# A change to a kernel

A Trainium2 kernel in Tile for eight cores. Each change is traced through the code before it is run; then its result is given, and at the end why.

## The inputs

From the reference program:

~~~python
kernel_name = 'mk_seq_preln_d1_jaxref_r8_150055'
~~~

The reference program's inputs, by name, type and shape, before any split over the cores:

~~~text
L0_attn_x: bfloat16 [16, 256, 128]
L0_attn_w_q: bfloat16 [128, 1024]
L0_attn_w_k: bfloat16 [128, 1024]
L0_attn_w_v: bfloat16 [128, 2048]
L0_attn_w_a: bfloat16 [128, 16]
L0_attn_w_b: bfloat16 [128, 16]
L0_attn_w_g: bfloat16 [128, 2048]
L0_attn_w_out: bfloat16 [2048, 128]
L0_attn_A_log: bfloat16 [16]
L0_attn_dt_bias: bfloat16 [16]
L0_attn_conv_q: bfloat16 [1024, 4]
L0_attn_conv_k: bfloat16 [1024, 4]
L0_attn_conv_v: bfloat16 [2048, 4]
L0_attn_norm_w: bfloat16 [128]
L0_ffn_gate_w: bfloat16 [8, 128]
L0_ffn_wg: bfloat16 [8, 128, 176]
L0_ffn_wu: bfloat16 [8, 128, 176]
L0_ffn_wd: bfloat16 [8, 176, 128]
L0_ffn_swg: bfloat16 [128, 352]
L0_ffn_swu: bfloat16 [128, 352]
L0_ffn_swd: bfloat16 [352, 128]
~~~

## The kernel

This version passes the check below. Parts that the changes do not touch are left out, as marked.

~~~python
import numpy as np
import ml_dtypes
import concourse.bass as bass
import concourse.tile as tile
from concourse import mybir
BF = mybir.dt.bfloat16
F32 = mybir.dt.float32
AF = mybir.ActivationFunctionType
OP = mybir.AluOpType
AX = mybir.AxisListType
DUMP = None
def input_shard_spec():
    return {"L0_attn_x": (("core_a", "core_b", "hbm"), None, None)}
def _consts():
    t = np.arange(128)
    same = (t[:, None] // 64) == (t[None, :] // 64)
    lo = t % 64
    i64 = np.arange(64)
    i32 = np.arange(32)
    q = t // 32
    parts = {}
    parts["ident"] = np.eye(128)
# ... lines 23 to 35 left out
    def lvl(b):
        rr, cc = r[:, None], i32[None, :]
        return (rr // (2 * b) == cc // (2 * b)) & ((rr // b) % 2 == 0) & ((cc // b) % 2 == 1)
# ... lines 39 to 47 left out
    return np.concatenate(cols, 1).astype(ml_dtypes.bfloat16), offs
def bc(ap, axis, n):
    a = ap.unsqueeze(axis)
    s = list(a.shape)
    s[axis] = n
    return a.broadcast_to(s)
def kernel(tc, ins, outs):
    body(tc, ins, outs)
def body(tc, ins, outs, single=False):
    nc = tc.nc
    V, S, P, T = nc.vector, nc.scalar, nc.gpsimd, nc.tensor
    x = ins["L0_attn_x"]
    out = outs[0]
    def dump(name, ap, shape, dt=F32):
        if single and DUMP is not None:
            DUMP(name, ap, shape, dt)
    nosync = mybir.DependencyInfo(mybir.DependencyClass.NoSync, mybir.DependencyReason.DATA)
    ph = {"load": None, "insts": []}
    def act_phase(name):
        ld = S.preload_act_table_set(name)
        for i in ph["insts"]:
            tc.add_manual_dep(ld.ins, i.ins.name, nosync, reason="act table phase")
        ph["load"], ph["insts"] = ld, [ld]
    def act(**kw):
        i = S.activation(**kw)
        tc.add_manual_dep(i.ins, ph["load"].ins.name, nosync, reason="act table phase")
        ph["insts"].append(i)
        return i
    from contextlib import ExitStack
    with ExitStack() as es:
        cp = es.enter_context(tc.tile_pool(name="const", bufs=1))
# ... lines 79 to 81 left out
        zp = esw.enter_context(tc.tile_pool(name="zero", bufs=1))
        wp2 = esw.enter_context(tc.tile_pool(name="work2", bufs=2))
        wp1 = esw.enter_context(tc.tile_pool(name="work1", bufs=1))
        _ctr = [0]
        def nm(pfx):
            _ctr[0] += 1
            return "%s_%d" % (pfx, _ctr[0])
        def ps2(shape, dt=F32):
            return pp2.tile(shape, dt, name=nm("p2"), tag="p2")
        def ps1(shape, dt=F32):
            return pp1.tile(shape, dt, name=nm("p1"), tag="p1")
        def w2(shape, dt, tag):
            return wp2.tile(shape, dt, name=nm(tag), tag=tag)
        def w1(shape, dt, tag):
            return wp1.tile(shape, dt, name=nm(tag), tag=tag)
        cur = [cp]
        def ct(shape, dt=BF, name=None):
            name = name or nm("c")
            return cur[0].tile(shape, dt, name=name, tag=name)
        es2 = ExitStack()
        ep = es2.enter_context(tc.tile_pool(name="early", bufs=1))
        ep2 = es2.enter_context(tc.tile_pool(name="early2", bufs=2))
        ep3 = es2.enter_context(tc.tile_pool(name="early3", bufs=3))
        def et(shape, dt, name):
            return ep.tile(shape, dt, name=name, tag=name)
        def e2(shape, dt, tag):
            return ep2.tile(shape, dt, name=nm(tag), tag=tag)
# ... lines 109 to 118 left out
        def C(k):
            o, n = offs[k]
            return cst[:, o:o + n]
# ... lines 122 to 133 left out
        for m2 in range(4):
            cq = ep3.tile([128, 2, 256, 4], BF, name=nm("cq"), tag="cq")
            for kq, k_ in enumerate("kq"):
                nc.sync.dma_start(out=cq[:, kq].rearrange("p c j -> p (c j)"), in_=convf[k_][m2 * 1024:(m2 + 1) * 1024].partition_broadcast(128))
            cqs.append(cq)
# ... lines 139 to 142 left out
        cvs = []
        for nb in range(4):
            cv = ep3.tile([128, 512, 4], BF, name=nm("cq"), tag="cq")
            nc.sync.dma_start(out=cv[:].rearrange("p c j -> p (c j)"), in_=convf["v"][nb * 2048:(nb + 1) * 2048].partition_broadcast(128))
            cvs.append(cv)
        zb = zp.tile([128, 2, 5, 16, 128], BF, name="zb", tag="zb")
        for s_ in range(2):
            for k_ in range(5):
                P.memset(zb[:, s_, k_].rearrange("p a b -> p (a b)").bitcast(F32), 0.0)
        epsln = ct([128, 1], F32, "epsln")
        V.memset(epsln[:], 1e-5)
        epsl2 = ct([128, 1], F32, "epsl2")
        V.memset(epsl2[:], 1e-6)
        act_phase("natural_log_exp_and_others")
        def layernorm(src, nme, cis):
            n = len(cis)
            mv = ct([128, n, 2], F32, "mv" + nme)
            for k_, ci in enumerate(cis):
                st = w2([128, 6], F32, "st")
                V.bn_stats(out=st[:], in_=src[:, ci, :])
                V.bn_aggr(out=mv[:, k_, :], in_=st[:])
            rs = ct([128, n], F32, "rs" + nme)
            lt = ct([128, n], F32, "lt" + nme)
            act(out=lt[:], in_=mv[:, :, 1], func=AF.Ln, bias=epsln[:])
            act(out=rs[:], in_=lt[:], func=AF.Exp, scale=-0.5)
            xn = ct([128, n, 128], BF, "xn" + nme)
            pt = ps1([128, n, 2, 64], BF)
            for k_, ci in enumerate(cis):
                V.tensor_scalar(out=xn[:, k_, :], in0=src[:, ci, :], scalar1=mv[:, k_, 0:1], scalar2=rs[:, k_:k_ + 1], op0=OP.subtract, op1=OP.mult)
                T.transpose(out=pt[:, k_].rearrange("p a b -> p (a b)"), in_=xn[:, k_, :], identity=C("ident"))
            return pt
        xTc = et([128, 8, 67], BF, "xTc")
        pt = layernorm(xs, "a", [0, 1, 2, 3])
        xT4 = xTc[:].rearrange("p (c h) t -> p c h t", h=2)
        V.memset(xTc[:, 0:2, 0:3], 0.0)
        V.tensor_copy(out=xT4[:, :, :, 3:67], in_=pt[:])
        for hf in range(2):
            V.tensor_copy(out=xT4[:, 1:4, hf, 0:3], in_=pt[:, 0:3, 1 - hf, 61:64])
        xj = et([128, 4, 8, 64], BF, "xj")
        for j in (3, 0, 1, 2):
            V.tensor_copy(out=xj[:, j], in_=xTc[:, :, j:j + 64])
        def xl(j, ci):
            return xj[:, j, 2 * ci:2 * ci + 2, :].rearrange("p a t -> p (a t)")
        pab = ps1([128, 4, 32])
        for ci in range(4):
            T.matmul(out=pab[:, ci, :], lhsT=xl(3, ci), rhs=wab[:], start=True, stop=True)
        dtf = ct([128, 16], F32, "dtf")
        V.tensor_copy(out=dtf[:], in_=dtb[:])
        Aex = ct([128, 16], F32, "Aex")
        act(out=Aex[:], in_=alog[:], func=AF.Exp)
        z = ct([128, 4, 16], F32, "z")
        V.tensor_tensor(out=z[:], in0=pab[:, :, 0:16], in1=bc(dtf[:], 1, 4), op=OP.add)
        az = ct([128, 4, 16], F32, "az")
        V.scalar_tensor_tensor(out=az[:], in0=z[:], scalar=-1.0, in1=z[:], op0=OP.mult, op1=OP.max)
        ez = ct([128, 4, 16], F32, "ez")
        act(out=ez[:], in_=az[:], func=AF.Exp, scale=-1.0)
        u = ct([128, 4, 16], F32, "u")
        V.tensor_scalar(out=u[:], in0=ez[:], scalar1=1.0, scalar2=None, op0=OP.add)
        lu = ct([128, 4, 16], F32, "lu")
        act(out=lu[:], in_=u[:], func=AF.Ln)
        nb_ = ct([128, 4, 16], F32, "nb_")
        V.tensor_scalar(out=nb_[:], in0=pab[:, :, 16:32], scalar1=-1.0, scalar2=80.0, op0=OP.mult, op1=OP.min)
        eb = ct([128, 4, 16], F32, "eb")
        act(out=eb[:], in_=nb_[:], func=AF.Exp)
        d0 = ct([128, 4, 16], F32, "d0")
        V.tensor_scalar(out=d0[:], in0=u[:], scalar1=1.0, scalar2=None, op0=OP.subtract)
        q0 = ct([128, 4, 16], F32, "q0")
        V.tensor_scalar(out=q0[:], in0=d0[:], scalar1=0.0, scalar2=None, op0=OP.is_equal)
        V.tensor_tensor(out=d0[:], in0=d0[:], in1=q0[:], op=OP.add)
        V.reciprocal(out=d0[:], in_=d0[:])
        V.tensor_tensor(out=lu[:], in0=lu[:], in1=q0[:], op=OP.add)
        V.tensor_tensor(out=lu[:], in0=lu[:], in1=d0[:], op=OP.mult)
        V.tensor_tensor(out=lu[:], in0=lu[:], in1=ez[:], op=OP.mult)
        V.scalar_tensor_tensor(out=lu[:], in0=z[:], scalar=0.0, in1=lu[:], op0=OP.max, op1=OP.add)
        g = ct([128, 4, 16], F32, "g")
        V.scalar_tensor_tensor(out=g[:], in0=lu[:], scalar=-1.0, in1=bc(Aex[:], 1, 4), op0=OP.mult, op1=OP.mult)
        ghl = ct([128, 2, 4, 16], BF, "ghl")
        V.tensor_copy(out=ghl[:, 0], in_=g[:])
        V.tensor_tensor(out=ghl[:, 1], in0=g[:], in1=ghl[:, 0], op=OP.subtract)
        beta = ct([128, 4, 16], F32, "beta")
        V.tensor_scalar(out=eb[:], in0=eb[:], scalar1=0.5, scalar2=0.5, op0=OP.mult, op1=OP.add)
        V.reciprocal(out=beta[:], in_=eb[:])
        Vt = ct([128, 4, 2048], BF, "Vt")
        Rs = []
        for ci in range(4):
            R = []
            for hl in range(2):
                r_ = Vt[:, ci, hl * 1024:(hl + 1) * 1024].rearrange("p (h i) -> p h i", i=64)
                (V if (ci, hl) in ((0, 1), (1, 1), (2, 1)) else P).tensor_tensor(out=r_, in0=bc(C("triC"), 1, 16), in1=bc(ghl[:, hl, ci, :], 2, 64), op=OP.mult)
                R.append(r_)
            Rs.append(R)
        act_phase("silu_and_others")
        qkT = ct([128, 8, 2, 8, 64], BF, "qkT")
        pn = ep_pn = pp1.tile([128, 4, 8, 2, 2], F32, name="pn", tag="p1")
        for mt in range(8):
            wj = ep3.tile([128, 4, 2, 128], BF, name=nm("wj"), tag="wj")
            V.tensor_tensor(out=wj[:], in0=bc(wqk[:, :, mt * 128:(mt + 1) * 128], 1, 4), in1=cqs[mt // 2][:, :, (mt % 2) * 128:(mt % 2) * 128 + 128, :].rearrange("p k c j -> p j k c"), op=OP.mult)
            pq = ps2([128, 2, 512])
            for kq in range(2):
                for j in range(4):
                    T.matmul(out=pq[:, kq], lhsT=wj[:, j, kq, :], rhs=xj[:, j], start=(j == 0), stop=(j == 3))
            act(out=qkT[:, mt].rearrange("p a s t -> p (a s t)"), in_=pq[:].rearrange("p a t -> p (a t)"), func=AF.Silu)
            sq = ep.tile([128, 2, 8, 64], BF, name=nm("sq"), tag="sq")
            V.tensor_tensor(out=sq[:], in0=qkT[:, mt], in1=qkT[:, mt], op=OP.mult)
            for ci in range(4):
                for kq in range(2):
                    T.matmul(out=pn[:, ci, mt, kq, :], lhsT=sq[:, kq, 2 * ci:2 * ci + 2, :].rearrange("p a t -> p (a t)"), rhs=cst[:, offs["half0"][0]:offs["half0"][0] + 256:128], start=True, stop=True)
        pG = ps1([128, 4, 64])
        for k_, (nme, nn) in enumerate((("inclU", 0), ("strict2", 1), ("half0", 2), ("half1", 3))):
# ... lines 252 to 256 left out
        ES = ct([128, 2, 4, 8], F32, "ES")
# ... lines 258 to 267 left out
        V.tensor_tensor(out=gam[:], in0=rk[:, 0], in1=rk[:, 0], op=OP.mult)
        gamn = ct([128, 4, 16], F32, "gamn")
        V.scalar_tensor_tensor(out=gamn[:], in0=gam[:], scalar=-1.0, in1=beta[:], op0=OP.mult, op1=OP.mult)
        V.tensor_tensor(out=gam[:], in0=gam[:], in1=beta[:], op=OP.mult)
        nre = ct([128, 4, 16], F32, "nre")
        V.scalar_tensor_tensor(out=nre[:], in0=rk[:, 0], scalar=-1.0, in1=eGt[:, 0], op0=OP.mult, op1=OP.mult)
        ev1 = ct([128, 1], F32, "ev1")
        V.tensor_copy(out=ev1[:], in_=C("even1"))
        rkie = ct([128, 4, 16], F32, "rkie")
        V.tensor_scalar(out=rkie[:], in0=rki[:], scalar1=ev1[:], scalar2=None, op0=OP.mult)
        sqs = ct([128, 4, 16], F32, "sqs")
        V.tensor_scalar(out=sqs[:], in0=rk[:, 1], scalar1=0.125, scalar2=None, op0=OP.mult)
        s2 = ct([128, 4, 16], F32, "s2")
        V.scalar_tensor_tensor(out=s2[:], in0=sqs[:], scalar=1.0 / 128, in1=sqs[:], op0=OP.mult, op1=OP.mult)
        D = ct([128, 4, 16, 64], BF, "D")
        EG = ct([128, 4, 2, 8, 64], BF, "EG")
        def decay(ci):
            R = Rs[ci]
            pd = ps2([128, 2, 8, 64])
            for hh in range(2):
                for hl in range(2):
                    T.matmul(out=pd[:, hh], lhsT=C("strict2"), rhs=R[hl][:, hh * 8:(hh + 1) * 8, :], start=(hl == 0), stop=False)
                T.matmul(out=pd[:, hh], lhsT=C("ident"), rhs=bc(C("negm"), 1, 8), start=False, stop=True)
            act(out=D[:, ci], in_=pd[:].rearrange("p a b i -> p (a b) i"), func=AF.Exp)
            if ci > 0:
                pe = ps2([128, 2, 8, 64])
                for hl in range(2):
                    for par in range(2):
                        for hf in range(2):
                            rows = slice(hf * 64, hf * 64 + 64)
                            T.matmul(out=pe[par * 64:(par + 1) * 64, hf], lhsT=C("half%d" % hf)[rows, 0:64], rhs=R[hl][rows, par::2, :], start=(hl == 0), stop=(hl == 1))
                act(out=EG[:, ci], in_=pe[:], func=AF.Exp)
        for ci in range(4):
            decay(ci)
        I = C("ident")
        WT, Kd = {}, {}
        def bd4(dst, src, off):
            for q in range(4):
                rows = slice(q * 32, q * 32 + 32)
                o = off(q)
                if q % 2:
                    S.copy(out=dst[rows, :, q * 32:q * 32 + 32], in_=src[rows, :, o:o + 32])
                else:
                    P.tensor_copy(out=dst[rows, :, q * 32:q * 32 + 32], in_=src[rows, :, o:o + 32])
        ST = {}
        recdone = set()
        def front(ci):
            T64 = w2([128, 16, 64], BF, "T64")
            V.tensor_tensor(out=T64[:], in0=D[:, ci], in1=bc(C("strictm"), 1, 16), op=OP.mult)
            P.tensor_tensor(out=T64[:], in0=T64[:], in1=bc(gamn[:, ci], 2, 64), op=OP.mult)
            Pc = w2([128, 16, 64], BF, "Pc")
            pk = ps1([128, 16, 64], BF)
            for mt in range(8):
                T.transpose(out=pk[:, 2 * mt:2 * mt + 2, :].rearrange("p a b -> p (a b)"), in_=qkT[:, mt, 0, 2 * ci:2 * ci + 2, :].rearrange("p a b -> p (a b)"), identity=I)
            kT = w1([128, 16, 64], BF, "kT")
            S.copy(out=kT[:], in_=pk[:])
            yield
            for hg in range(2):
                pkq = ps2([128, 2, 4, 2, 64])
                for m4 in range(4):
                    for par in range(2):
                        for hf in range(2):
                            mt = hg * 4 + m4
                            pr_ = slice(par * 64, par * 64 + 64)
                            T.matmul(out=pkq[hf * 64:hf * 64 + 64, par, m4], lhsT=qkT[pr_, mt, 0, 2 * ci + hf, :], rhs=qkT[pr_, mt, :, 2 * ci + hf, :], start=True, stop=True)
                hs = slice(hg * 8, hg * 8 + 8)
                V.tensor_tensor(out=T64[:, hs].rearrange("p (m r) i -> p r m i", r=2), in0=pkq[:, :, :, 0, :], in1=T64[:, hs].rearrange("p (m r) i -> p r m i", r=2), op=OP.mult)
                V.tensor_tensor(out=Pc[:, hs].rearrange("p (m r) i -> p r m i", r=2), in0=pkq[:, :, :, 1, :], in1=D[:, ci, hs].rearrange("p (m r) i -> p r m i", r=2), op=OP.mult)
                yield
            TT = w2([128, 16, 64], BF, "TT")
            V.transpose(out=TT[:].rearrange("p h i -> p (h i)"), in_=T64[:].rearrange("p h i -> p (h i)"))
            Kt = None
            if ci > 0:
                Kt = w2([128, 16, 64], BF, "Kt")
                P.tensor_tensor(out=Kt[:], in0=kT[:], in1=bc(nre[:, ci], 2, 64), op=OP.mult)
                for hf in range(2):
                    V.tensor_tensor(out=EG[:, ci, hf], in0=qkT[:, :, 1, 2 * ci + hf, :], in1=EG[:, ci, hf], op=OP.mult)
            if ci < 3:
                Kd[ci] = w2([128, 16, 64], BF, "Kd")
                P.tensor_tensor(out=Kd[ci][:], in0=kT[:], in1=bc(eGt[:, 1, ci], 2, 64), op=OP.mult)
            ST[ci] = (Pc, TT, Kt)
            yield
        def back(ci):
# ... lines 351 to 356 left out
            F = None
            for rnd in range(3):
# ... lines 359 to 362 left out
                F = w2([128, 16, 32], BF, "F")
# ... lines 364 to 367 left out
            def set_FT(F):
                FT = w2([128, 16, 32], BF, "FT")
                V.transpose(out=FT[:].rearrange("p h i -> p (h i)"), in_=F[:].rearrange("p h i -> p (h i)"))
                bd4(FTb, FT, lambda q: 0)
            for b in (4, 8, 16):
# ... lines 373 to 377 left out
                U = w2([128, 16, 32], BF, "U")
# ... lines 379 to 383 left out
                F = w2([128, 16, 32], BF, "F")
# ... lines 385 to 391 left out
            U = w2([128, 16, 32], BF, "U")
# ... lines 393 to 402 left out
            YV = w2([128, 16, 64], BF, "YV")
            V.tensor_tensor(out=YV[:, :, 0:32], in0=F[:], in1=bc(rkie[:, ci], 2, 32), op=OP.mult)
            V.tensor_tensor(out=YV[:, :, 32:64], in0=pf[:], in1=bc(rki[:, ci], 2, 32), op=OP.mult)
            for hf in range(2):
                rows = slice(hf * 64, hf * 64 + 64)
                P.tensor_copy(out=YVb[rows, :, hf * 64:hf * 64 + 64], in_=YV[rows])
            yield
            if ci > 0:
                pw = ps2([128, 2, 8, 64])
                for mt in range(8):
                    for par in range(2):
                        for hf in range(2):
                            rows = slice(hf * 64, hf * 64 + 64)
                            T.matmul(out=pw[par * 64:par * 64 + 64, hf, mt], lhsT=Kt[rows, 2 * mt + par, :], rhs=YV[rows, 2 * mt + par, :], start=True, stop=True)
                WT[ci] = w2([128, 2, 8, 64], BF, "WT")
                S.copy(out=WT[ci][:], in_=pw[:])
                yield
        SG = ct([128, 4, 2048], BF, "SG")
        def vg():
            act_phase("silu_and_others")
            for nb in range(4):
                cs = slice(nb * 512, nb * 512 + 512)
                wj = e2([128, 4, 512], BF, "wvj")
                for j2 in range(2):
                    V.tensor_tensor(out=wj[:, 2 * j2:2 * j2 + 2], in0=bc(wv[:, cs], 1, 2), in1=cvs[nb][:, :, 2 * j2:2 * j2 + 2].rearrange("p c j -> p j c"), op=OP.mult)
                for cp_ in range(2):
                    pv = ps2([128, 2, 512])
                    for k_ in range(2):
                        for j in range(4):
                            T.matmul(out=pv[:, k_], lhsT=xl(j, cp_ * 2 + k_), rhs=wj[:, j], start=(j == 0), stop=(j == 3))
                    act(out=Vt[:, 2 * cp_:2 * cp_ + 2, cs], in_=pv[:], func=AF.Silu)
                    pg = ps2([128, 2, 512])
                    for k_ in range(2):
                        T.matmul(out=pg[:, k_], lhsT=xl(3, cp_ * 2 + k_), rhs=wg_[:, cs], start=True, stop=True)
                    act(out=SG[:, 2 * cp_:2 * cp_ + 2, cs], in_=pg[:], func=AF.Silu)
                    yield
        x1 = ct([128, 4, 128], F32, "x1")
        Sst = [None, None]
        pools = {}
        def lw1(shape, dt, tag):
            return pools["l1"].tile(shape, dt, name=nm(tag), tag=tag)
        def l2(shape, dt, tag):
            return pools["l2"].tile(shape, dt, name=nm(tag), tag=tag)
        def rec(ci):
            s_ = ci % 2
            PTb, YVb = zb[:, s_, 3], zb[:, s_, 4]
            dl = l2([128, 16, 128], BF, "dl")
            y = SG[:, ci].rearrange("p (h d) -> p h d", d=128)
            oss = l2([128, 16], F32, "oss")
            for hg in range(2):
                hs = slice(hg * 8, hg * 8 + 8)
                pdl = ps2([128, 2, 4, 128])
                for m4 in range(4):
                    for par in range(2):
                        h = hg * 8 + m4 * 2 + par
                        T.matmul(out=pdl[:, par, m4], lhsT=YVb[:, h], rhs=Vt[:, ci, h * 128:(h + 1) * 128], start=(m4 == 0), stop=(ci == 0), skip_group_check=True)
                if ci > 0:
                    for m4 in range(4):
                        for par in range(2):
                            for hf in range(2):
                                b = hf ^ (ci & 1)
                                pr_ = slice(par * 64, par * 64 + 64)
                                T.matmul(out=pdl[hf * 64:hf * 64 + 64, par, m4], lhsT=WT[ci][pr_, hf, hg * 4 + m4, :], rhs=Sst[b][pr_, hg * 4 + m4, :], start=False, stop=True, skip_group_check=True)
                V.tensor_tensor(out=dl[:, hs].rearrange("p (m r) d -> p r m d", r=2), in0=pdl[:], in1=bc(gam[:, ci, hs].rearrange("p (m r) -> p r m", r=2), 3, 128), op=OP.mult)
                yield
            Sold = list(Sst)
            if ci < 3:
                for b in range(2):
                    hf = b ^ (ci & 1)
                    rows = slice(hf * 64, hf * 64 + 64)
                    pS = ps2([128, 8, 128])
                    for mt in range(8):
                        for par in range(2):
                            T.matmul(out=pS[par * 64:par * 64 + 64, mt], lhsT=Kd[ci][rows, 2 * mt + par, :], rhs=dl[rows, 2 * mt + par, :], start=True, stop=True)
                    Sn = l2([128, 8, 128], BF, "S%d" % b)
                    if ci == 0:
                        S.copy(out=Sn[:], in_=pS[:])
                    else:
                        sm = lw1([128, 8, 128], BF, "sm")
                        P.tensor_tensor(out=sm[:], in0=Sold[b][:], in1=bc(ES[:, hf, ci, :], 2, 128), op=OP.mult)
                        V.tensor_tensor(out=Sn[:], in0=pS[:], in1=sm[:], op=OP.add)
                    Sst[b] = Sn
                    yield
            yT = lw1([128, 16, 2, 64], BF, "yT")
            for hg in range(2):
                hs = slice(hg * 8, hg * 8 + 8)
                po = ps2([128, 2, 4, 128])
                for m4 in range(4):
                    for par in range(2):
                        h = hg * 8 + m4 * 2 + par
                        T.matmul(out=po[:, par, m4], lhsT=PTb[:, h], rhs=dl[:, h], start=(m4 == 0), stop=(ci == 0), skip_group_check=True)
                if ci > 0:
                    for m4 in range(4):
                        for par in range(2):
                            for hf in range(2):
                                b = hf ^ (ci & 1)
                                pr_ = slice(par * 64, par * 64 + 64)
                                T.matmul(out=po[hf * 64:hf * 64 + 64, par, m4], lhsT=EG[pr_, ci, hf, hg * 4 + m4, :], rhs=Sold[b][pr_, hg * 4 + m4, :], start=False, stop=True, skip_group_check=True)
                V.tensor_tensor(out=y[:, hs].rearrange("p (m r) d -> p r m d", r=2), in0=po[:], in1=y[:, hs].rearrange("p (m r) d -> p r m d", r=2), op=OP.mult)
                for par in range(2):
                    for m4 in range(4):
                        h = hg * 8 + m4 * 2 + par
                        scr = l2([128, 128], BF, "scr")
                        S.activation(out=scr[:], in_=po[:, par, m4], func=AF.Square, accum_out=oss[:, h:h + 1])
                yield
                fac = l2([128, 8], F32, "fac")
                V.tensor_tensor(out=fac[:], in0=oss[:, hs], in1=s2[:, ci, hs], op=OP.mult)
                act(out=fac[:], in_=fac[:], func=AF.Ln, bias=epsln[:])
                act(out=fac[:], in_=fac[:], func=AF.Exp, scale=-0.5)
                V.tensor_tensor(out=fac[:], in0=fac[:], in1=sqs[:, ci, hs], op=OP.mult)
                dg = l2([128, 8, 64], BF, "dg")
                P.tensor_tensor(out=dg[:], in0=bc(C("id64"), 1, 8), in1=bc(fac[:], 2, 64), op=OP.mult)
                pyT = ps2([128, 2, 8, 64])
                for hl in range(8):
                    for hf in range(2):
                        rows = slice(hf * 64, hf * 64 + 64)
                        T.matmul(out=pyT[:, hf, hl], lhsT=y[rows, hg * 8 + hl], rhs=dg[rows, hl], start=True, stop=True)
                S.copy(out=yT[:, hs].rearrange("p h f t -> p f h t"), in_=pyT[:])
                yield
            pa = ps1([128, 128])
            for h in range(16):
                T.matmul(out=pa[:], lhsT=yT[:, h].rearrange("p f t -> p (f t)"), rhs=wo[:, h], start=(h == 0), stop=(h == 15))
            V.tensor_tensor(out=x1[:, ci], in0=pa[:], in1=xs[:, ci], op=OP.add)
            recdone.add(ci)
        def run(*gens):
            gens = list(gens)
            while gens:
                for g_ in list(gens):
                    try:
                        next(g_)
                    except StopIteration:
                        gens.remove(g_)
        def seq(*gens):
            for g_ in gens:
                yield from g_
        vg_ = vg()
        def take(g_, n):
            for _ in range(n):
                next(g_, None)
                yield
        run(front(0), front(1), take(vg_, 3))
        b01 = [back(0), back(1)]
        run(*[take(g_, 7) for g_ in b01], take(vg_, 5))
        run(*b01, seq(front(2), front(3)))
        es2.close()
        lp1 = es.enter_context(tc.tile_pool(name="late1", bufs=1, reuse_waits="tile"))
        pools["l1"] = lp1
        pools["l2"] = es.enter_context(tc.tile_pool(name="late2", bufs=2, reuse_waits="tile"))
        cur[0] = lp1
        wo = lp1.tile([128, 16, 128], BF, name="wo", tag="wo")
        nc.sync.dma_start(out=wo[:], in_=ins["L0_attn_w_out"][:, :].rearrange("(h p) d -> p h d", p=128))
        nw = lp1.tile([128, 1], BF, name="nw", tag="nw")
        nc.sync.dma_start(out=nw[:], in_=ins["L0_attn_norm_w"][:].unsqueeze(1))
        nwf = lp1.tile([128, 1], F32, name="nwf", tag="nwf")
        V.tensor_copy(out=nwf[:], in_=nw[:])
        V.tensor_scalar(out=wo[:], in0=wo[:], scalar1=nwf[:], scalar2=None, op0=OP.mult)
        gw = ct([128, 8], BF, "gw")
        nc.sync.dma_start(out=gw[:], in_=ins["L0_ffn_gate_w"][:, :].rearrange("e d -> d e"), allow_slow_non_contiguous=True)
        fA, fR = {}, {}
        for nme, key in (("g", "L0_ffn_wg"), ("u", "L0_ffn_wu")):
# ... lines 563 to 578 left out
        swd = ct([128, 3, 128], BF, "swd")
        nc.sync.dma_start(out=swg[:], in_=ins["L0_ffn_swg"][:, :])
        nc.sync.dma_start(out=swu[:], in_=ins["L0_ffn_swu"][:, :])
        sd = ins["L0_ffn_swd"]
        nc.sync.dma_start(out=swd[:, 0:2, :], in_=sd[0:256, :].rearrange("(a p) d -> p a d", p=128))
        nc.sync.dma_start(out=swd[0:96, 2, :], in_=sd[256:352, :])
        act_phase("natural_log_exp_and_others")
        fin = ct([128, 4, 128], BF, "fin")
        FF = {}
        def ln2_gate(hb):
            cis = [2 * hb, 2 * hb + 1]
            pt2 = layernorm(x1, "b%d" % hb, cis)
            x2T = lp1.tile([128, 2, 128], BF, name=nm("x2T"), tag="x2T")
            V.tensor_copy(out=x2T[:], in_=pt2[:].rearrange("p c a b -> p c (a b)"))
            plg = ps1([128, 2, 8])
            for k_ in range(2):
                T.matmul(out=plg[:, k_], lhsT=x2T[:, k_], rhs=gw[:], start=True, stop=True)
            lg = l2([128, 2, 8], F32, "lg")
            V.tensor_copy(out=lg[:], in_=plg[:])
            m8 = l2([128, 2, 8], F32, "m8")
            for k_ in range(2):
                V.max(out=m8[:, k_], in_=lg[:, k_])
            msk = l2([128, 2, 8], F32, "msk")
            V.tensor_tensor(out=msk[:], in0=lg[:], in1=m8[:, :, 1:2].broadcast_to([128, 2, 8]), op=OP.is_ge)
            V.tensor_tensor(out=lg[:], in0=lg[:], in1=m8[:, :, 0:1].broadcast_to([128, 2, 8]), op=OP.subtract)
            act(out=lg[:], in_=lg[:], func=AF.Exp)
            Zs = l2([128, 2, 2], F32, "Zs")
            V.tensor_reduce(out=Zs[:, :, 0], in_=lg[:], axis=AX.X, op=OP.add)
            V.tensor_tensor(out=lg[:], in0=lg[:], in1=msk[:], op=OP.mult)
            V.tensor_reduce(out=Zs[:, :, 1], in_=lg[:], axis=AX.X, op=OP.add)
            V.scalar_tensor_tensor(out=Zs[:, :, 1], in0=Zs[:, :, 0], scalar=1e-20, in1=Zs[:, :, 1], op0=OP.mult, op1=OP.add)
            V.reciprocal(out=Zs[:, :, 1], in_=Zs[:, :, 1])
            wgt = l2([128, 2, 8], F32, "wgt")
            V.tensor_tensor(out=wgt[:], in0=lg[:], in1=Zs[:, :, 1:2].broadcast_to([128, 2, 8]), op=OP.mult)
            FF[hb] = (x2T, wgt)
        def ffn(hb):
            x2T, wgt = FF[hb]
            x2f = x2T[:].rearrange("p c t -> p (c t)")
            def glu(lg_, lu_, M, name):
                ph_ = ps1([128, 2, 256])
                T.matmul(out=ph_[:M, 0], lhsT=lg_, rhs=x2f, start=True, stop=True)
                T.matmul(out=ph_[:M, 1], lhsT=lu_, rhs=x2f, start=True, stop=True)
                sg = l2([128, 256], BF, "sg")
                act(out=sg[:M], in_=ph_[:M, 0], func=AF.Silu)
                hh = lp1.tile([128, 256], BF, name=nm(name), tag=name)
                V.tensor_tensor(out=hh[:M], in0=ph_[:M, 1], in1=sg[:M], op=OP.mult)
                return hh
            hS, hA, hR = [], [], []
            for e in range(8):
                hA.append(glu(fA["g"][:, e], fA["u"][:, e], 128, "hA%d" % e))
                yield
            for e in range(4):
                hR.append(glu(fR["g"][:, e].rearrange("p a b -> p (a b)"), fR["u"][:, e].rearrange("p a b -> p (a b)"), 128, "hR%d" % e))
                yield
            for k_ in range(3):
                M = 128 if k_ < 2 else 96
                hS.append(glu(swg[:, k_ * 128:k_ * 128 + M], swu[:, k_ * 128:k_ * 128 + M], M, "hS%d" % k_))
                yield
            for k2 in range(2):
                ci = 2 * hb + k2
                ts_ = slice(k2 * 128, k2 * 128 + 128)
                pe2 = ps2([128, 8, 128])
                for e in range(8):
                    T.matmul(out=pe2[:, e], lhsT=hA[e][:, ts_], rhs=fdA[:, e], start=True, stop=False)
                    T.matmul(out=pe2[:, e], lhsT=hR[e // 2][:, ts_], rhs=fdR[:, e], start=False, stop=True)
                mw = lw1([128, 8, 128], BF, "sm")
                V.tensor_tensor(out=mw[:], in0=pe2[:], in1=bc(wgt[:, k2], 2, 128), op=OP.mult)
                yield
                psh = ps1([128, 128])
                for k_ in range(3):
                    M = 128 if k_ < 2 else 96
                    T.matmul(out=psh[:], lhsT=hS[k_][:M, ts_], rhs=swd[:M, k_], start=(k_ == 0), stop=False)
                for e in range(8):
                    T.matmul(out=psh[:], lhsT=I, rhs=mw[:, e], start=False, stop=(e == 7))
                V.tensor_tensor(out=fin[:, ci], in0=psh[:], in1=x1[:, ci], op=OP.add)
                yield
        run(seq(rec(0), rec(1)), back(2), back(3))
        ln2_gate(0)
        run(rec(2))
        act_phase("silu_and_others")
        f0 = ffn(0)
        for _ in range(6):
            next(f0)
        run(f0)
        act_phase("natural_log_exp_and_others")
        run(rec(3))
        ln2_gate(1)
        act_phase("silu_and_others")
        run(ffn(1))
        def store(ci, every, nr):
            for hf in range(2):
                b = hf ^ (ci & 1)
                dst = out[b:(2 * nr if nr > 1 else b + 1):2, ci * 64:(ci + 1) * 64, :].rearrange("r p d -> p r d")
                nc.sync.dma_start(out=dst, in_=every[hf * 64:(hf + 1) * 64])
        if single:
            for ci in range(4):
                store(ci, fin[:, ci].unsqueeze(1), 1)
        else:
            qf = qkT[:].rearrange("p a b c d -> p (a b c d)")
            evs = [qf[:, k_ * 2048:(k_ + 1) * 2048].rearrange("p (r f) -> p r f", r=8) for k_ in range(2)]
# ... lines 679 to 687 left out
~~~

## The check

Each version is built for the chip and then run in the instruction-level simulator with its race detector on. The run must end, and the outputs must be finite and agree with the reference within bounds. A version can fail by a data race, a semaphore race, a deadlock, NaN or inf, wrong values, a read of memory that it has not written, or a refusal by the build. The simulator fills memory that was never written with NaN and refuses most reads of bytes that still belong to an earlier tile. Tile gives a tile its slot at its first write; tiles of one tag take their slots in the order in which the code first writes them, while other ready work may be reordered; a deadlock over slots is found when the kernel is built. The race detector takes semaphore waits and drains, with what follows from them, as order. Queue order serves between TensorE's matmuls and transposes, except in the row-tile case below; on another engine it does not order a compute instruction's write after an earlier compute instruction's read, whatever the distance. It also counts as data races, when nothing orders them, two engines on one PSUM bank and 32-partition quadrant, reads included; two matmuls from different row tiles of one tiling mode into one bank and quadrant; and two Pool instructions in which different Q7 cores both read or both write the same 16 partitions, the cores being counted from each operand's start partition. A wait on an engine's compute instruction covers its earlier compute instructions. Most reads of SBUF or PSUM bytes last written under another tensor's name are refused, padding included.

## Change 1, to the kernel above

~~~diff
--- before.py
+++ after.py
@@ -146,15 +146,27 @@
             nc.sync.dma_start(out=cv[:].rearrange("p c j -> p (c j)"), in_=convf["v"][nb * 2048:(nb + 1) * 2048].partition_broadcast(128))
             cvs.append(cv)
         zb = zp.tile([128, 2, 5, 16, 128], BF, name="zb", tag="zb")
-        for s_ in range(2):
+        def zero(s_):
             for k_ in range(5):
                 P.memset(zb[:, s_, k_].rearrange("p a b -> p (a b)").bitcast(F32), 0.0)
+        zero(0)
         epsln = ct([128, 1], F32, "epsln")
         V.memset(epsln[:], 1e-5)
         epsl2 = ct([128, 1], F32, "epsl2")
         V.memset(epsl2[:], 1e-6)
         act_phase("natural_log_exp_and_others")
-        def layernorm(src, nme, cis):
+        def newton(eng, x_, y_, t_):
+            eng.tensor_scalar(out=y_.bitcast(mybir.dt.int32), in0=x_.bitcast(mybir.dt.int32), scalar1=-0.5, scalar2=float(0x5F3759DF), op0=OP.mult, op1=OP.add)
+            for _ in range(2):
+                eng.tensor_tensor(out=t_, in0=y_, in1=y_, op=OP.mult)
+                if eng is V:
+                    V.scalar_tensor_tensor(out=t_, in0=t_, scalar=-0.5, in1=x_, op0=OP.mult, op1=OP.mult)
+                    V.scalar_tensor_tensor(out=y_, in0=t_, scalar=1.5, in1=y_, op0=OP.add, op1=OP.mult)
+                else:
+                    eng.tensor_tensor(out=t_, in0=t_, in1=x_, op=OP.mult)
+                    eng.tensor_scalar(out=t_, in0=t_, scalar1=-0.5, scalar2=1.5, op0=OP.mult, op1=OP.add)
+                    eng.tensor_tensor(out=y_, in0=y_, in1=t_, op=OP.mult)
+        def layernorm(src, nme, cis, tables=True):
             n = len(cis)
             mv = ct([128, n, 2], F32, "mv" + nme)
             for k_, ci in enumerate(cis):
@@ -163,8 +175,13 @@
                 V.bn_aggr(out=mv[:, k_, :], in_=st[:])
             rs = ct([128, n], F32, "rs" + nme)
             lt = ct([128, n], F32, "lt" + nme)
-            act(out=lt[:], in_=mv[:, :, 1], func=AF.Ln, bias=epsln[:])
-            act(out=rs[:], in_=lt[:], func=AF.Exp, scale=-0.5)
+            if tables:
+                act(out=lt[:], in_=mv[:, :, 1], func=AF.Ln, bias=epsln[:])
+                act(out=rs[:], in_=lt[:], func=AF.Exp, scale=-0.5)
+            else:
+                ve = ct([128, n], F32, "ve" + nme)
+                V.tensor_scalar(out=ve[:], in0=mv[:, :, 1], scalar1=1e-5, scalar2=None, op0=OP.add)
+                newton(V, ve[:], rs[:], lt[:])
             xn = ct([128, n, 128], BF, "xn" + nme)
             pt = ps1([128, n, 2, 64], BF)
             for k_, ci in enumerate(cis):
@@ -183,6 +200,8 @@
             V.tensor_copy(out=xj[:, j], in_=xTc[:, :, j:j + 64])
         def xl(j, ci):
             return xj[:, j, 2 * ci:2 * ci + 2, :].rearrange("p a t -> p (a t)")
+        hp = tc.high_priority(offset=400)
+        hp.__enter__()
         pab = ps1([128, 4, 32])
         for ci in range(4):
             T.matmul(out=pab[:, ci, :], lhsT=xl(3, ci), rhs=wab[:], start=True, stop=True)
@@ -219,18 +238,22 @@
         ghl = ct([128, 2, 4, 16], BF, "ghl")
         V.tensor_copy(out=ghl[:, 0], in_=g[:])
         V.tensor_tensor(out=ghl[:, 1], in0=g[:], in1=ghl[:, 0], op=OP.subtract)
+        hp.__exit__(None, None, None)
         beta = ct([128, 4, 16], F32, "beta")
         V.tensor_scalar(out=eb[:], in0=eb[:], scalar1=0.5, scalar2=0.5, op0=OP.mult, op1=OP.add)
         V.reciprocal(out=beta[:], in_=eb[:])
-        Vt = ct([128, 4, 2048], BF, "Vt")
+        D = ct([128, 4, 16, 64], BF, "D")
+        EG = ct([128, 4, 2, 8, 64], BF, "EG")
         Rs = []
         for ci in range(4):
             R = []
             for hl in range(2):
-                r_ = Vt[:, ci, hl * 1024:(hl + 1) * 1024].rearrange("p (h i) -> p h i", i=64)
-                (V if (ci, hl) in ((0, 1), (1, 1), (2, 1)) else P).tensor_tensor(out=r_, in0=bc(C("triC"), 1, 16), in1=bc(ghl[:, hl, ci, :], 2, 64), op=OP.mult)
+                r_ = D[:, ci] if hl == 0 else EG[:, ci].rearrange("p f m i -> p (f m) i")
+                P.tensor_tensor(out=r_, in0=bc(C("triC"), 1, 16), in1=bc(ghl[:, hl, ci, :], 2, 64), op=OP.mult)
                 R.append(r_)
             Rs.append(R)
+            if ci == 1:
+                zero(1)
         act_phase("silu_and_others")
         qkT = ct([128, 8, 2, 8, 64], BF, "qkT")
         pn = ep_pn = pp1.tile([128, 4, 8, 2, 2], F32, name="pn", tag="p1")
@@ -279,8 +302,6 @@
         V.tensor_scalar(out=sqs[:], in0=rk[:, 1], scalar1=0.125, scalar2=None, op0=OP.mult)
         s2 = ct([128, 4, 16], F32, "s2")
         V.scalar_tensor_tensor(out=s2[:], in0=sqs[:], scalar=1.0 / 128, in1=sqs[:], op0=OP.mult, op1=OP.mult)
-        D = ct([128, 4, 16, 64], BF, "D")
-        EG = ct([128, 4, 2, 8, 64], BF, "EG")
         def decay(ci):
             R = Rs[ci]
             pd = ps2([128, 2, 8, 64])
@@ -288,7 +309,6 @@
                 for hl in range(2):
                     T.matmul(out=pd[:, hh], lhsT=C("strict2"), rhs=R[hl][:, hh * 8:(hh + 1) * 8, :], start=(hl == 0), stop=False)
                 T.matmul(out=pd[:, hh], lhsT=C("ident"), rhs=bc(C("negm"), 1, 8), start=False, stop=True)
-            act(out=D[:, ci], in_=pd[:].rearrange("p a b i -> p (a b) i"), func=AF.Exp)
             if ci > 0:
                 pe = ps2([128, 2, 8, 64])
                 for hl in range(2):
@@ -296,9 +316,11 @@
                         for hf in range(2):
                             rows = slice(hf * 64, hf * 64 + 64)
                             T.matmul(out=pe[par * 64:(par + 1) * 64, hf], lhsT=C("half%d" % hf)[rows, 0:64], rhs=R[hl][rows, par::2, :], start=(hl == 0), stop=(hl == 1))
+            act(out=D[:, ci], in_=pd[:].rearrange("p a b i -> p (a b) i"), func=AF.Exp)
+            if ci > 0:
                 act(out=EG[:, ci], in_=pe[:], func=AF.Exp)
-        for ci in range(4):
-            decay(ci)
+        decay(0)
+        decay(1)
         I = C("ident")
         WT, Kd = {}, {}
         def bd4(dst, src, off):
@@ -417,6 +439,7 @@
                 WT[ci] = w2([128, 2, 8, 64], BF, "WT")
                 S.copy(out=WT[ci][:], in_=pw[:])
                 yield
+        Vt = ct([128, 4, 2048], BF, "Vt")
         SG = ct([128, 4, 2048], BF, "SG")
         def vg():
             act_phase("silu_and_others")
@@ -443,12 +466,11 @@
             return pools["l1"].tile(shape, dt, name=nm(tag), tag=tag)
         def l2(shape, dt, tag):
             return pools["l2"].tile(shape, dt, name=nm(tag), tag=tag)
-        def rec(ci):
+        RS = {}
+        def recA(ci):
             s_ = ci % 2
             PTb, YVb = zb[:, s_, 3], zb[:, s_, 4]
             dl = l2([128, 16, 128], BF, "dl")
-            y = SG[:, ci].rearrange("p (h d) -> p h d", d=128)
-            oss = l2([128, 16], F32, "oss")
             for hg in range(2):
                 hs = slice(hg * 8, hg * 8 + 8)
                 pdl = ps2([128, 2, 4, 128])
@@ -483,6 +505,13 @@
                         V.tensor_tensor(out=Sn[:], in0=pS[:], in1=sm[:], op=OP.add)
                     Sst[b] = Sn
                     yield
+            RS[ci] = (dl, Sold)
+        def recB(ci, eng):
+            s_ = ci % 2
+            PTb = zb[:, s_, 3]
+            dl, Sold = RS[ci]
+            y = SG[:, ci].rearrange("p (h d) -> p h d", d=128)
+            oss = l2([128, 16], F32, "oss")
             yT = lw1([128, 16, 2, 64], BF, "yT")
             for hg in range(2):
                 hs = slice(hg * 8, hg * 8 + 8)
@@ -505,13 +534,17 @@
                         scr = l2([128, 128], BF, "scr")
                         S.activation(out=scr[:], in_=po[:, par, m4], func=AF.Square, accum_out=oss[:, h:h + 1])
                 yield
-                fac = l2([128, 8], F32, "fac")
-                V.tensor_tensor(out=fac[:], in0=oss[:, hs], in1=s2[:, ci, hs], op=OP.mult)
-                act(out=fac[:], in_=fac[:], func=AF.Ln, bias=epsln[:])
-                act(out=fac[:], in_=fac[:], func=AF.Exp, scale=-0.5)
-                V.tensor_tensor(out=fac[:], in0=fac[:], in1=sqs[:, ci, hs], op=OP.mult)
+            recdone.add(ci)
+            fx, fac, ft = (l2([128, 16], F32, k_) for k_ in ("fx", "fac", "ft"))
+            eng.tensor_tensor(out=fx[:], in0=oss[:], in1=s2[:, ci], op=OP.mult)
+            eng.tensor_scalar(out=fx[:], in0=fx[:], scalar1=1e-5, scalar2=None, op0=OP.add)
+            newton(eng, fx[:], fac[:], ft[:])
+            eng.tensor_tensor(out=fac[:], in0=fac[:], in1=sqs[:, ci], op=OP.mult)
+            yield
+            for hg in range(2):
+                hs = slice(hg * 8, hg * 8 + 8)
                 dg = l2([128, 8, 64], BF, "dg")
-                P.tensor_tensor(out=dg[:], in0=bc(C("id64"), 1, 8), in1=bc(fac[:], 2, 64), op=OP.mult)
+                (V if (eng is V and hg == 1) else P).tensor_tensor(out=dg[:], in0=bc(C("id64"), 1, 8), in1=bc(fac[:, hs], 2, 64), op=OP.mult)
                 pyT = ps2([128, 2, 8, 64])
                 for hl in range(8):
                     for hf in range(2):
@@ -523,7 +556,7 @@
             for h in range(16):
                 T.matmul(out=pa[:], lhsT=yT[:, h].rearrange("p f t -> p (f t)"), rhs=wo[:, h], start=(h == 0), stop=(h == 15))
             V.tensor_tensor(out=x1[:, ci], in0=pa[:], in1=xs[:, ci], op=OP.add)
-            recdone.add(ci)
+            yield
         def run(*gens):
             gens = list(gens)
             while gens:
@@ -540,7 +573,12 @@
             for _ in range(n):
                 next(g_, None)
                 yield
-        run(front(0), front(1), take(vg_, 3))
+        def dec23():
+            decay(2)
+            yield
+            decay(3)
+            yield
+        run(front(0), front(1), seq(dec23(), take(vg_, 2)))
         b01 = [back(0), back(1)]
         run(*[take(g_, 7) for g_ in b01], take(vg_, 5))
         run(*b01, seq(front(2), front(3)))
@@ -582,46 +620,51 @@
         sd = ins["L0_ffn_swd"]
         nc.sync.dma_start(out=swd[:, 0:2, :], in_=sd[0:256, :].rearrange("(a p) d -> p a d", p=128))
         nc.sync.dma_start(out=swd[0:96, 2, :], in_=sd[256:352, :])
-        act_phase("natural_log_exp_and_others")
         fin = ct([128, 4, 128], BF, "fin")
         FF = {}
-        def ln2_gate(hb):
-            cis = [2 * hb, 2 * hb + 1]
-            pt2 = layernorm(x1, "b%d" % hb, cis)
-            x2T = lp1.tile([128, 2, 128], BF, name=nm("x2T"), tag="x2T")
+        def ln2_gate(cis):
+            n = len(cis)
+            tag = "%d" % n
+            pt2 = layernorm(x1, "b%d" % cis[0], cis, tables=False)
+            x2T = l2([128, n, 128], BF, "x2T" + tag)
             V.tensor_copy(out=x2T[:], in_=pt2[:].rearrange("p c a b -> p c (a b)"))
-            plg = ps1([128, 2, 8])
-            for k_ in range(2):
+            plg = ps1([128, n, 8])
+            for k_ in range(n):
                 T.matmul(out=plg[:, k_], lhsT=x2T[:, k_], rhs=gw[:], start=True, stop=True)
-            lg = l2([128, 2, 8], F32, "lg")
+            yield
+            lg, th, msk, wgt = (l2([128, n, 8], F32, k_ + tag) for k_ in ("lg", "th", "msk", "wgt"))
+            m8 = l2([128, n, 8], F32, "m8" + tag)
             V.tensor_copy(out=lg[:], in_=plg[:])
-            m8 = l2([128, 2, 8], F32, "m8")
-            for k_ in range(2):
+            for k_ in range(n):
                 V.max(out=m8[:, k_], in_=lg[:, k_])
-            msk = l2([128, 2, 8], F32, "msk")
-            V.tensor_tensor(out=msk[:], in0=lg[:], in1=m8[:, :, 1:2].broadcast_to([128, 2, 8]), op=OP.is_ge)
-            V.tensor_tensor(out=lg[:], in0=lg[:], in1=m8[:, :, 0:1].broadcast_to([128, 2, 8]), op=OP.subtract)
-            act(out=lg[:], in_=lg[:], func=AF.Exp)
-            Zs = l2([128, 2, 2], F32, "Zs")
+            V.tensor_tensor(out=th[:], in0=lg[:], in1=m8[:, :, 0:1].broadcast_to([128, n, 8]), op=OP.subtract)
+            act(out=th[:], in_=th[:], func=AF.Tanh, scale=0.5)
+            V.tensor_tensor(out=msk[:], in0=lg[:], in1=m8[:, :, 1:2].broadcast_to([128, n, 8]), op=OP.is_ge)
+            V.tensor_scalar(out=lg[:], in0=th[:], scalar1=-1.0, scalar2=1.0, op0=OP.mult, op1=OP.add)
+            V.reciprocal(out=lg[:], in_=lg[:])
+            V.scalar_tensor_tensor(out=lg[:], in0=th[:], scalar=1.0, in1=lg[:], op0=OP.add, op1=OP.mult)
+            Zs = l2([128, n, 2], F32, "Zs" + tag)
             V.tensor_reduce(out=Zs[:, :, 0], in_=lg[:], axis=AX.X, op=OP.add)
             V.tensor_tensor(out=lg[:], in0=lg[:], in1=msk[:], op=OP.mult)
             V.tensor_reduce(out=Zs[:, :, 1], in_=lg[:], axis=AX.X, op=OP.add)
             V.scalar_tensor_tensor(out=Zs[:, :, 1], in0=Zs[:, :, 0], scalar=1e-20, in1=Zs[:, :, 1], op0=OP.mult, op1=OP.add)
             V.reciprocal(out=Zs[:, :, 1], in_=Zs[:, :, 1])
-            wgt = l2([128, 2, 8], F32, "wgt")
-            V.tensor_tensor(out=wgt[:], in0=lg[:], in1=Zs[:, :, 1:2].broadcast_to([128, 2, 8]), op=OP.mult)
-            FF[hb] = (x2T, wgt)
-        def ffn(hb):
-            x2T, wgt = FF[hb]
+            V.tensor_tensor(out=wgt[:], in0=lg[:], in1=Zs[:, :, 1:2].broadcast_to([128, n, 8]), op=OP.mult)
+            FF[cis[0]] = (x2T, wgt)
+            yield
+        def ffn(cis):
+            n = len(cis)
+            N = 128 * n
+            x2T, wgt = FF[cis[0]]
             x2f = x2T[:].rearrange("p c t -> p (c t)")
             def glu(lg_, lu_, M, name):
-                ph_ = ps1([128, 2, 256])
+                ph_ = ps1([128, 2, N])
                 T.matmul(out=ph_[:M, 0], lhsT=lg_, rhs=x2f, start=True, stop=True)
                 T.matmul(out=ph_[:M, 1], lhsT=lu_, rhs=x2f, start=True, stop=True)
                 sg = l2([128, 256], BF, "sg")
-                act(out=sg[:M], in_=ph_[:M, 0], func=AF.Silu)
+                act(out=sg[:M, :N], in_=ph_[:M, 0], func=AF.Silu)
                 hh = lp1.tile([128, 256], BF, name=nm(name), tag=name)
-                V.tensor_tensor(out=hh[:M], in0=ph_[:M, 1], in1=sg[:M], op=OP.mult)
+                V.tensor_tensor(out=hh[:M, :N], in0=ph_[:M, 1], in1=sg[:M, :N], op=OP.mult)
                 return hh
             hS, hA, hR = [], [], []
             for e in range(8):
@@ -634,8 +677,7 @@
                 M = 128 if k_ < 2 else 96
                 hS.append(glu(swg[:, k_ * 128:k_ * 128 + M], swu[:, k_ * 128:k_ * 128 + M], M, "hS%d" % k_))
                 yield
-            for k2 in range(2):
-                ci = 2 * hb + k2
+            for k2, ci in enumerate(cis):
                 ts_ = slice(k2 * 128, k2 * 128 + 128)
                 pe2 = ps2([128, 8, 128])
                 for e in range(8):
@@ -652,19 +694,13 @@
                     T.matmul(out=psh[:], lhsT=I, rhs=mw[:, e], start=False, stop=(e == 7))
                 V.tensor_tensor(out=fin[:, ci], in0=psh[:], in1=x1[:, ci], op=OP.add)
                 yield
-        run(seq(rec(0), rec(1)), back(2), back(3))
-        ln2_gate(0)
-        run(rec(2))
-        act_phase("silu_and_others")
-        f0 = ffn(0)
-        for _ in range(6):
-            next(f0)
-        run(f0)
-        act_phase("natural_log_exp_and_others")
-        run(rec(3))
-        ln2_gate(1)
-        act_phase("silu_and_others")
-        run(ffn(1))
+        def call(f, *a):
+            yield from f(*a)
+        run(seq(recA(0), recA(1), recB(0, P), recB(1, P)), back(2), back(3))
+        run(seq(recA(2), recA(3)), seq(ln2_gate([0, 1])))
+        run(seq(recB(2, P), call(ln2_gate, [2])), call(ffn, [0, 1]))
+        run(seq(recB(3, V), call(ln2_gate, [3])), call(ffn, [2]))
+        run(ffn([3]))
         def store(ci, every, nr):
             for hf in range(2):
                 b = hf ^ (ci & 1)
~~~

### Trace

1. The hunks in order.
 - `zero(s_)`: the Pool memsets of `zb` are split; `zero(1)` moves in among the `Rs` products.
 - `newton`, and `layernorm(..., tables=False)`: new tile `ve`.
 - `hp`: priority around `pab` to `ghl`.
 - `Rs` now lives in `D` and `EG` instead of `Vt`, all on Pool; `D`, `EG` and `Vt` are declared elsewhere.
 - `decay`: the `D` Exp comes after the `pe` matmuls; `decay(2)` and `decay(3)` move into `dec23`.
 - `rec` becomes `recA` and `recB`, with `RS`, new tags `fx` and `ft`, a wider `fac`, and `recdone.add` moved.
 - `ln2_gate` and `ffn` take lists; the gate uses Tanh; new `l2` tags.
 - A new schedule at the end, with the late `act_phase` calls removed.

2. `zb`. `zero(0)` fills the five planes of half 0; `zero(1)` fills half 1 after the `ci == 1` products. Half 1 belongs to odd chunks, as `zb[:, s_, 3]` with `s_ = ci % 2` shows. The first fill of half 1 comes from `back(1)`, created after all of this, so the memset still precedes it in the trace. The block copies on Pool start at partitions 64 and 96 in places, so Q7 cores differ from the memset's; the Trainium skill's GPSIMD page warns that program order does not hold between cores. Both access one tile, whose dependency is tracked. The relation is the same for both halves.

3. `Rs` in `D`/`EG`. Could an Exp destroy a product still needed? For `ci = 0`: `R[0] = D[:, 0]`, `R[1] = EG[:, 0]` viewed as [128, 16, 64]. The `pd` matmuls read both; `act(out=D[:, 0])` follows, and `EG[:, 0]` is never overwritten or used later. For `ci = 1`: `pd` reads both, then `pe` reads `R[hl][rows, par::2, :]` from both, and only then come `act(out=D[:, ci]...)` and `act(out=EG[:, ci]...)`. The old position of the `D` Exp would have destroyed `R[0]` before `pe`; the new one does not. The write after read is on one tile and is tracked across engines.

4. `decay(2)` and `decay(3)` now run among `front(0)` and `front(1)`. Those fronts touch `D[:, 0]`, `D[:, 1]` and `EG[:, 1]` only. `front(2)` is traced two `run` calls later, so `D[:, 2]` is ready in trace order. `pd` and `pe` are both live, needing two "p2" slots of two banks each; the pool's count is left out. The tag's other users free their slots without needing a decay tile, so two slots are enough.

5. Activation phase. `seq(dec23(), take(vg_, 2))`: round 1 emits `decay(2)`, round 2 `decay(3)`, round 3 starts `vg` and its `act_phase("silu_and_others")`. That load is made to follow every earlier Exp, and none of those waits on `vg`. No NoSync cycle appears. `take` drops from 3 to 2, and the later `take(vg_, 5)` gives 7 of the 8 trips (4 `nb` times 2 `cp_`). Is the eighth trip of `vg` lost? The old counts gave 3 + 5 = 8.

6. Following that count: `take(vg_, 2)` takes trips 1 and 2, `take(vg_, 5)` takes trips 3 to 7. Does anything else consume `vg_`? The diff shows the first call changed and the second as unchanged context; no later line names `vg_`. Trip 8 is `nb = 3`, `cp_ = 1`: `act(out=Vt[:, 2:4, 1536:2048])` and the same range of `SG`. The generator yields after emitting each trip, so trip k is emitted by the k-th `next`; seven calls emit seven trips. A generator that is dropped emits nothing more.

7. Could `take` call one more? `for _ in range(n): next(g_, None); yield` makes exactly n calls: after the n-th yield the loop ends. `run` drives each until StopIteration, adding none. The lines from `es2.close()` onward are printed except 563 to 578 and 679 to 687; those load FFN weights and do the final exchange, and `es2.close()` has by then released `wvj`, `cvs` and `xj`, which trip 8 would need. So trip 8 is never emitted.

8. Consequence. `recA(2)` reads `rhs=Vt[:, ci, h * 128:(h + 1) * 128]` for h = 0 to 15. Heads 12 to 15 cover columns 1536 to 2047 of `Vt[:, 2]`, and likewise `Vt[:, 3]` in `recA(3)`. Does an older writer cover these bytes? Before the change `Rs` wrote columns 0 to 2047 of every `Vt[:, ci]`; now nothing but `vg` writes `Vt`, as the `Vt = ct(...)` line sits directly before it. `SG[:, 2, 1536:2048]`, read as `y[:, hs]` in `recB(2, P)`, is unwritten too. `ct` gives each name its own slot, so no earlier tile of the tag supplies data.

9. How it shows. The tile has its slot from its other writes, so the build has an address. The bytes were never written: memory holds NaN there, or belongs to no earlier tile in the const pool. The first reader is the `pdl` matmul of `recA(2)` with `hg = 1`, `m4 = 2`, on the NaN operand. Its product goes to `dl`, to the state and to `fin`. The class is a read of unwritten memory, which on the way also gives NaN.

10. `recA`/`recB`. `back(2)` refills half 0 of `zb`, and its guard is among the left-out lines of `back`. `recdone.add(ci)` stands after both `hg` passes over `PTb`, and `YVb` is read in `recA`, earlier. With two `dl` slots, `dl` of chunk 2 is written after `recB(0, P)` is traced. `S0`/`S1` also have two: chunk 2's state takes chunk 0's slot, last read in `recB(1, P)`, already traced.

11. `newton`. The seed goes through fp32, so the low bits of the integer are rounded, and two steps bring a few percent to about 5e-6. Pool gets only `tensor_tensor` and `tensor_scalar` on SBUF. The gate's (1 + t)/(1 − t) with t = tanh(x/2) equals exp(x), with x at most 0, so the denominator is at least 1. `msk` reads `lg` before it is overwritten.

12. `ffn`. For n = 1, `ts_` is 0:128 and `hh[:M, :N]` writes 128 columns, so nothing unwritten is read. `FF[0]`, `FF[2]` and `FF[3]` are set in a `run` before the one that reads them.

13. Weighing. The lost trip of `vg` is certain on every schedule, provided no left-out line advances `vg_`. The slot and guard questions closed or are only possible. The forecast is a refused or NaN read of `Vt` columns 1536 to 2047 for chunk 2, with the unwritten read met before any output comparison.

Verdict before the run: it reads memory that it has not written, or goes out of bounds (chance of passing: 4 in 100).

### Result

The version read memory that it had not written, or went out of bounds.

~~~text
concourse.bass_interp.WorkerFailure: Worker process crashed during simulation: 1 (exit code 1), 2 (exit code 1), 3 (exit code 1), 4 (exit code 1), 5 (exit code 1), 6 (exit code 1), 7 (exit code 1), 8 (exit code 1)
Worker 1 raised RuntimeError: Attempt to read data for sbuf tensor Vt_508 (id: 80) accessed memory that's uninitialized
(The other workers' errors are in this exception's `raised`, and on stderr.)
~~~

## Trying a fix

Steps 5 to 8 found it: the uninitialized `Vt_508` is `Vt`, whose last trip of `vg` is never emitted after `take(vg_, 2)` and `take(vg_, 5)`. The repair must supply an eighth advance; the first `take` is where the change removed one.

~~~diff
--- before.py
+++ after.py
@@ -579,5 +579,5 @@
             decay(3)
             yield
-        run(front(0), front(1), seq(dec23(), take(vg_, 2)))
+        run(front(0), front(1), seq(dec23(), take(vg_, 3)))
         b01 = [back(0), back(1)]
         run(*[take(g_, 7) for g_ in b01], take(vg_, 5))
~~~

3 + 5 advances emit all eight trips, so every column of `Vt` and `SG` is written before `recA` and `recB` read it, while `dec23` still writes `D` and `EG` first. No tag is added, only one more `pv` and one more `pg` in the PSUM slots of the tag "p2". The first fault may have hidden one in `newton`, the Tanh gate or the left-out guard of `back(2)`; the printed code shows none, so a pass is likely. Chance of passing: 88 in 100.

The patched version passed the check.

The run confirms that eight advances suffice in the simulator; the patched version was not run on a chip. The patch cures the fault: the missing trip is computed. It gives up only the change's shorter first `take`, and by the count `take(vg_, 6)` in the next `run` would emit all eight trips too.

## Why change 1 failed

The rule comes from the code: a dropped generator emits nothing more, so the `next` calls over all its users must reach its yields. The passing kernel reached them with `take(vg_, 3)` and `take(vg_, 5)`. A chip, not run, would be harmed: it would multiply whatever bytes lie there, and the silu values of heads 12 to 15 of chunks 2 and 3 would be missing.

The trace in hindsight. Step 6 decided it by its count, and step 8 followed it to the tensor that the message names.

Step 2 names partition 96 for Pool, which the printed lines do not show: in them `bd4` gives the odd `q`, partitions 32 and 96, to `S.copy`, and the Pool copies start at 0 and 64. Step 4 gives a false reason for "two slots are enough": the `pkq` tiles are freed by reads that need `D[:, ci]`, or `T64` made from it, though for `front(0)` and `front(1)` that comes from `decay(0)` and `decay(1)`, traced earlier. The number of `pp2` slots is left out, and the pass of the patched version shows only that it sufficed. Step 7 is false in saying that trip 8 needs `cvs`: with `cp_ = 1` it uses the `wj` that trip 7 built, so of the three it needs `wvj` and `xj` only. Its conclusion stands, because no later printed line names `vg_`. Step 9 named the right class, but its NaN went no further: the simulator refused the read itself.

Step 10 rested, for the guard on half 0 of `zb`, on left-out lines of `back`. The pass of the patched version settles in the simulator the doubts on `zb`, `Rs`, `newton` and the `ffn` widths.

To carry over. When a change alters how many times a shared generator is advanced, add up all its advances against its yields, and check whether a buffer's former second writer was removed in the same change.
